# A change to a kernel

A Trainium2 kernel in raw Bass. Each change is traced through the code before it is run; then its result is given, and at the end why.

## The inputs

The reference program's inputs, by name, type and shape:

~~~text
L0_attn_hidden_states: float32 [4, 256, 512]
L0_attn_Wq: float32 [4096, 512]
L0_attn_Wk: float32 [1024, 512]
L0_attn_Wv: float32 [1024, 512]
L0_attn_Wo: float32 [512, 4096]
L0_attn_Wg: float32 [4096, 512]
L0_attn_Win: float32 [32, 512]
L0_attn_dt_bias: float32 [32]
L0_attn_A_log_bias: float32 [32]
L0_attn_gnorm_w: float32 [128]
L0_ffn_w_gate: float32 [1376, 512]
L0_ffn_w_up: float32 [1376, 512]
L0_ffn_w_down: float32 [512, 1376]
L0_c: float32 [4, 512]
L0_wmod: float32 [512, 3072]
~~~

## The kernel

This version passes the check below. Parts that the changes do not touch are left out, as marked.

~~~python
from contextlib import ExitStack
import concourse.bass as bass
from concourse import mybir
ALU = mybir.AluOpType
ACT = mybir.ActivationFunctionType
F32 = mybir.dt.float32
F32R = mybir.dt.float32r
P = 128
B, L, HID = 4, 256, 512
H, KVH, D = 32, 8, 128
CHUNK = 128
INTER = 1376
EPS = 1e-5
GRP = H // KVH
KT = HID // P
NT = B * L // P
CPB = L // CHUNK
IT = -(-INTER // P)
HALF = B * L // 2
assert CHUNK == P and D == P and CPB == 2 and HALF == 512 and GRP == 4 and NT == 8
# ... lines 21 to 31 left out
SA, CA, GA, SB, CB, GB = range(6)
# ... lines 33 to 36 left out
def three_products(pe, out, w_hi, w_lo, x_hi, x_lo, first, last):
    pe.matmul(out, w_hi, x_hi, start=first, stop=False)
    pe.matmul(out, w_hi, x_lo, start=False, stop=False)
    return pe.matmul(out, w_lo, x_hi, start=False, stop=last)
def build(nc, x_in, cT_in, wmod_in, wq_in, wg_in, wkv_in, wo_in, win_in, rows_in, gnorm_in,
          wgu_in, wd_in, cst_in, out):
    modrow = nc.dram_tensor("modrow", (2, B * HID), F32, kind="Internal").ap()
    gT_dram = nc.dram_tensor("gT_dram", (H, B * L), F32, kind="Internal").ap()
    with ExitStack() as outer:
# ... lines 46 to 51 left out
        tok = sb("tok", [P, NT, 3, H])
        modT = sb("modT", [P, 4, KT, B])
# ... lines 54 to 58 left out
        block_attention(nc, cst, x1, hT_hi, hT_lo, tok, modT, gnorm, ident, modrow, gT_dram,
                        x_in, cT_in, wmod_in, wq_in, wg_in, wkv_in, wo_in, win_in, rows_in,
                        gnorm_in, cst_in, wgu_in, norm_rows, raw_pair)
        block_ffn(nc, x1, hT_hi, hT_lo, modT, ident, modrow, wgu_in, wd_in, out, norm_rows,
                  raw_pair)
class Norm:
    def __init__(self, ctx, nc, tag, rows, x1, hT_hi, hT_lo, shift, scale, ident, banks,
                 in_place, hf, rows_given=False):
        def sb(name, shape, dt=F32):
            return ctx.enter_context(nc.sbuf_tensor(name + tag, shape, dt))
        def sem(name):
            return ctx.enter_context(nc.semaphore(name + tag))
        self.nc, self.x1, self.hT_hi, self.hT_lo = nc, x1, hT_hi, hT_lo
        self.shift, self.scale, self.ident = shift, scale, ident
# ... lines 73 to 85 left out
        self.turned = sem("turned")
# ... lines 87 to 96 left out
    def vector_var(self, dve, i):
        dve.wait_ge(self.mv_done, (i + 1) * NT // 2)
        self.nc.vector.tensor_scalar(self.var[:, self.half(i)], self.mv[:, self.half(i), 1], EPS, None,
                                     ALU.add).then_inc(self.var_done, 1)
    def scalar_rstd(self, act, i):
# ... lines 102 to 105 left out
        nc.scalar.activation(self.rstd[:, self.half(i)], var, ACT.Exp, scale=-0.5)\
# ... lines 107 to 109 left out
    def vector_normalise(self, dve, t):
        if t % (NT // 2) == 0 and not self.rows_given:
            dve.wait_ge(self.rstd_done, t // (NT // 2) + 1)
        if t >= 4 and not self.in_place:
            dve.wait_ge(self.turned, t - 3)
# ... lines 115 to 119 left out
    def tensor_turn(self, pe, t):
# ... lines 121 to 123 left out
        for k in range(KT):
            last = self.nc.tensor.transpose(self.bank(t)[:, k], self.xn_of(t)[:, k * P:(k + 1) * P],
                                            self.ident)
        last.then_inc(self.turned, 1)
    def scalar_modulate(self, act, t):
        b = t // CPB
        act.wait_ge(self.turned, t + 1)
        if t >= self.hf_slots:
            act.wait_ge(self.lo_done, t - self.hf_slots + 1)
        for k in range(KT):
            last = self.nc.scalar.activation(self.hf[:, t % self.hf_slots, k], self.bank(t)[:, k], ACT.Identity,
                                             bias=self.shift[:, k, b:b + 1],
                                             scale=self.scale[:, k, b:b + 1])
        last.then_inc(self.hf_done, 1)
# ... lines 138 to 148 left out
def block_attention(nc, cst, x1, hT_hi, hT_lo, tok, modT, gnorm, ident, modrow, gT_dram,
                    x_in, cT_in, wmod_in, wq_in, wg_in, wkv_in, wo_in, win_in, rows_in,
                    gnorm_in, cst_in, wgu_in, norm_rows, raw_pair):
    with ExitStack() as ctx:
        def sb(name, shape, dt=F32):
            return ctx.enter_context(nc.sbuf_tensor(name, shape, dt))
        def ps(name):
            return ctx.enter_context(nc.psum_tensor(name, [P, HALF], F32))
        def sem(name):
            return ctx.enter_context(nc.semaphore(name))
        wq_hi, wq_lo = (sb(n, [P, GRP, KT, D], F32R) for n in ("wq_hi", "wq_lo"))
        wg_hi, wg_lo = (sb(n, [P, GRP, KT, D], F32R) for n in ("wg_hi", "wg_lo"))
        wkv_hi, wkv_lo = (sb(n, [P, KT, 2 * D], F32R) for n in ("wkv_hi", "wkv_lo"))
        wo_hi, wo_lo = (sb(n, [P, GRP, HID], F32R) for n in ("wo_hi", "wo_lo"))
        raw_q, raw_g = sb("raw_q", [P, KT, D]), sb("raw_g", [P, KT, D])
        raw_kv, raw_o = raw_pair, sb("raw_o", [P, GRP, HID])
        qT = sb("qT", [P, 2, GRP, HALF])
        sg = sb("sg", [P, 2, GRP, HALF])
        dec = sb("dec", [P, 2, GRP, CPB, CHUNK])
        v_hi, v_lo = sb("v_hi", [P, 2, CPB, D], F32R), sb("v_lo", [P, 2, CPB, D], F32R)
        kT = sb("kT", [P, 2, CPB * CHUNK])
        qe = sb("qe", [P, 2, GRP, CHUNK])
        scal = sb("scal", [P, NT, 3, GRP])
        kr = sb("kr", [P, CPB, D])
        v = sb("v", [P, CPB, D])
        vw = sb("vw", [P, GRP, D])
        state = sb("state", [P, GRP, D])
        work = sb("work", [P, GRP, CHUNK])
        prob, z = work, work
        sq = work[:].rearrange("p h i -> p (h i)")
        prob_hi, prob_lo = (sb(n, [P, GRP, CHUNK], F32R) for n in ("prob_hi", "prob_lo"))
        sq_hi, sq_lo = sb("sq_hi", [P, HALF], F32R), sb("sq_lo", [P, HALF], F32R)
        rms = sb("rms", [P, HALF])
        z_hi, z_lo = sb("z_hi", [P, GRP, CHUNK], F32R), sb("z_lo", [P, GRP, CHUNK], F32R)
        sig = sb("sig", [P, HALF])
        q_cos, q_sin = sb("q_cos", [P, HALF]), sb("q_sin", [P, HALF])
        k_cos, k_sin = (q_cos[:, i * CPB * D:(i + 1) * CPB * D].rearrange("p (c d) -> p c d", c=CPB)
                        for i in range(2))
        prob_tail = sig[:].rearrange("p (h i) -> p h i", h=GRP)
        ones = sb("ones_r", [P, P], F32R)
        eps_col = sb("eps_col", [P, 1])
        future = sb("future", [P, CHUNK])
# ... lines 191 to 194 left out
        rows = vw[:, 1, 0:2 * H].rearrange("p (r h) -> p r h", r=2)
        rate = vw[:, 1, 2 * H:3 * H]
        cT, sig_c = (vw[:, 2, i * KT * B:(i + 1) * KT * B] for i in range(2))
        z1, za, zs, zs2, zq, gdec = (
            raw_o[:, i // 2, i % 2 * NT * H:(i % 2 + 1) * NT * H].rearrange("p (t h) -> p t h", h=H)
            for i in range(6))
        zT = gT = [sq[0:H], rms[0:H]]
        tri = state[:, 0]
        hf = dec[:, 1].rearrange("p (s h) c i -> p s (h c) i", s=2)
        wmod = {SA: qT[:, 1], CA: sg[:, 1]}
        mod_rows = sg[0:B, 0, 0:2]
        ps_rows = {SA: ps_q[0:B], CA: ps_g[0:B]}
        ps_modT = ps_o[:, 0:2 * KT * B].rearrange("p (m k b) -> p m k b", m=2, k=KT)
        ps_z, ps_glast = (ps_o[:, i * NT * H:(i + 1) * NT * H].rearrange("p (t h) -> p t h", h=H)
                          for i in range(2))
        ps_zT = ps_gT = [ps_st, ps_ss]
        wmod[GA] = raw_o
# ... lines 212 to 218 stand in the diff
        gmag = q_cos[0:B]
        ps_rows.update({GA: ps_q[0:B], GB: ps_g[0:B], SB: ps_kv[0:B], CB: ps_q[0:B]})
        ps_late_modT = ps_q[:, 0:2 * KT * B].rearrange("p (m k b) -> p m k b", m=2, k=KT)
        grow, x_again = raw_o, [qT[:, 0], sg[:, 0]]
        norm = Norm(ctx, nc, "1", norm_rows, x1, hT_hi, hT_lo, modT[:, 0], modT[:, 1], ident,
                    [ps_s, ps_y, ps_st, ps_ss], True, hf)
        norm2 = Norm(ctx, nc, "2", norm_rows, x1, None, None, None, None, None, None, True, None)
        cosT = cst[:, C_COST:C_COST + L].unsqueeze(1).broadcast_to([P, 2, L])
        sinT = cst[:, C_SINT:C_SINT + L].unsqueeze(1).broadcast_to([P, 2, L])
        cos_k = cst[:, C_COS:C_COS + L].rearrange("p (c d) -> p c d", c=CPB)
        sin_k = cst[:, C_SIN:C_SIN + L].rearrange("p (c d) -> p c d", c=CPB)
        wh_loaded = sem("wh_loaded")
# ... lines 231 to 246 left out
        ss_ready = sem("ss_ready")
# ... lines 248 to 262 left out
        expg_done = sem("expg_done")
        mask_done = sem("mask_done")
# ... lines 265 to 276 left out
        lnss_done = sem("lnss_done")
# ... lines 278 to 282 left out
        future_done = sem("future_done")
# ... lines 284 to 295 left out
        mod_turned = sem("mod_turned")
# ... lines 297 to 303 left out
        exp_done = sem("exp_done")
        cum_ready = sem("cum_ready")
        gT_ready = sem("gT_ready")
        gT_copied = sem("gT_copied")
        gT_stored = sem("gT_stored")
        gates_ready = sem("gates_ready")
        guard = sem("guard")
# ... lines 311 to 331 left out
        def scale_sum(engine, who, t):
            engine.tensor_tensor(x1[:, t], x1[:, t], grow[:, t // CPB], ALU.mult)\
                .then_inc(scaled[who], 1)
        def add_x(engine, queue, who, t, n):
            queue.wait_ge(scaled[who], n + 1)
            queue.wait_ge(xa_loaded[t // 4], 16)
            engine.tensor_tensor(x1[:, t], x1[:, t], x_again[t // 4][:, t % 4], ALU.add)\
                .then_inc(residual[who], 1)
        @block.sync
        def _(sp):
            def load_mod(m):
                if m == GB:
                    for k in range(KT):
                        sp.dma_start(wmod[m][k], wmod_in[m][:, k]).then_inc(mod_loaded[m], 16)
                else:
                    sp.dma_start(wmod[m][:], wmod_in[m]).then_inc(mod_loaded[m], 16)
# ... lines 348 to 360 left out
            def load_dec(g, b):
                bn = (b + 1) % B
                src = gT_dram[group_slice(g, b, GRP), bn * L:(bn + 1) * L]
                sp.dma_start(dec[:, bn % 2].rearrange("p h c i -> p h (c i)"),
                             src.partition_broadcast(P)).then_inc(dec_loaded, 16)
            sp.dma_start(cT, cT_in).then_inc(c_loaded, 16)
            for half, m in enumerate((SA, CA)):
                load_mod(m)
                a = half * NT // 2
                sp.dma_start(x1[:, a:a + NT // 2], x_in[a:a + NT // 2].rearrange("t p n -> p t n"))\
                    .then_inc(x_loaded[half], 16)
            load_kv(0)
            load_head(0, 0, True)
# ... lines 374 to 384 stand in the diff
                if t % 2 == 0 and next_batch:
                    sp.wait_ge(prob_done, g * 8 + (t + 1))
                    load_dec(g, t // 2)
                if next_group and t < GRP:
                    load_head(g + 1, t)
                if next_group and t == 1:
                    sp.wait_ge(wo_split, g + 2)
                    load_o(g + 1)
                if next_group and t == 2:
                    sp.wait_ge(kv_split, g + 1)
                    load_kv(g + 1)
                if not next_group and t == 1:
                    sp.wait_ge(wo_split, KVH + 1)
                    load_mod(GA)
                    load_mod(GB)
            def tail(g, t):
# ... lines 401 to 408 stand in the diff
                sp.dma_start(modrow[i].rearrange("(b n) -> b n", b=B), gates[i])\
                    .then_inc(rows_stored, 16)
            store_gate(0)
            sp.wait_ge(rows_stored, 16)
            sp.dma_start(grow[:].rearrange("p b n -> p (b n)"),
                         modrow[0].partition_broadcast(P)).then_inc(ga_loaded, 16)
            for i in range(2):
                sp.wait_ge(rows_ready, 4 + i)
                a = i * NT // 2
                sp.dma_start(x_again[i], x_in[a:a + NT // 2].rearrange("t p n -> p t n"))\
                    .then_inc(xa_loaded[i], 16)
            sp.wait_ge(rows_ready, 6)
# ... lines 421 to 425 left out
        def _(pe):
            def q_block(g, t, first=False):
# ... lines 428 to 432 left out
                for k in range(KT):
                    cut = slice(half * HALF, (half + 1) * HALF)
                    last = three_products(nc.tensor, ps_q[:], wq_hi[:, j, k], wq_lo[:, j, k],
                                          hT_hi[:, k, cut], hT_lo[:, k, cut], k == 0, k == KT - 1)
                last.then_inc(q_ready, 1)
            def g_block(g, t, k_from, k_to, first=False):
# ... lines 439 to 441 left out
                for k in range(k_from, k_to):
                    cut = slice(half * HALF, (half + 1) * HALF)
                    last = three_products(nc.tensor, ps_g[:], wg_hi[:, j, k], wg_lo[:, j, k],
                                          hT_hi[:, k, cut], hT_lo[:, k, cut], k == 0, k == KT - 1)
                if k_to == KT:
                    last.then_inc(g_ready, 1)
            def kv_batch(g, b):
# ... lines 449 to 453 left out
                for c in range(CPB):
                    cut = slice((bn * CPB + c) * P, (bn * CPB + c + 1) * P)
                    for k in range(KT):
                        last = three_products(nc.tensor, ps_kv[:, c * 2 * D:(c + 1) * 2 * D],
                                              hT_hi[:, k, cut], hT_lo[:, k, cut],
                                              wkv_hi[:, k], wkv_lo[:, k], k == 0, k == KT - 1)
                last.then_inc(kv_ready, 1)
            def k_turn(g, b):
                pe.wait_ge(kr_done, g * 4 + (b + 2))
                pe.wait_ge(v_done, g * 4 + (b + 2))
                for c in range(CPB):
                    last = nc.tensor.transpose(ps_kv[:, c * P:(c + 1) * P], kr[:, c], ident)
                last.then_inc(kt_ready, 1)
            def out_product(g, t):
# ... lines 468 to 471 left out
                for h in range(GRP):
                    last = three_products(nc.tensor, ps_o[:], z_hi[:, h], z_lo[:, h],
                                          wo_hi[:, h], wo_lo[:, h], h == 0, h == GRP - 1)
                last.then_inc(o_ready, 1)
            def weights(m, k):
                return wmod[m][k] if m == GB else wmod[m][:, k]
            def mod_row(m):
                pe.wait_ge(mod_loaded[m], 16 * KT if m == GB else 16)
                for k in range(KT):
                    last = nc.tensor.matmul(ps_rows[m], silu_c[:, k * B:(k + 1) * B], weights(m, k),
                                            start=k == 0, stop=k == KT - 1)
                last.then_inc(rows_ready, 1)
            def mod_turn(dest, source, count):
                pe.wait_ge(rows_copied, count)
                for i in range(2):
                    for k in range(KT):
                        last = nc.tensor.transpose(dest[:, i, k], source[:, i, k * P:(k + 1) * P],
                                                   ident[0:B, 0:B])
                last.then_inc(mod_turned, 1)
            def softplus_argument():
                for i in range(2):
                    for k in range(KT):
                        cut = slice(i * HALF, (i + 1) * HALF)
                        last = three_products(nc.tensor, ps_zT[i][:], win_hi[:, k], win_lo[:, k],
                                              hT_hi[:, k, cut], hT_lo[:, k, cut], k == 0, k == KT - 1)
                    last.then_inc(zT_ready, 1)
            def softplus_turn():
                for t in range(NT):
                    if t % 4 == 0:
                        pe.wait_ge(zT_copied, t // 4 + 1)
                    last = nc.tensor.transpose(ps_z[:, t], zT[t // 4][:, t % 4 * P:(t % 4 + 1) * P],
                                               ident[0:H, 0:H])
                last.then_inc(z_ready, 1)
# ... lines 505 to 519 stand in the diff
            pe.wait_ge(cst_loaded, 16)
            norm.tensor_turn(pe, 0)
            mod_turn(ps_modT, mod_rows, 2)
            for t in range(1, 6):
                norm.tensor_turn(pe, t)
            pe.wait_ge(norm.lo_done, CPB)
            kv_batch(0, -1)
            norm.tensor_turn(pe, 6)
            norm.tensor_turn(pe, 7)
            pe.wait_ge(norm.lo_done, NT // 2)
            q_block(0, -4, True)
            g_block(0, -4, 0, KT, True)
# ... lines 532 to 544 left out
            def scores(g, t):
# ... lines 546 to 548 left out
                nc.tensor.matmul(ps_s[:].rearrange("p (h i) -> p h i", h=GRP),
                                 kT[:, b % 2, c * P:(c + 1) * P], qT[:, half, :, rows_of(t)],
                                 start=True, stop=True).then_inc(s_ready, 1)
            def y_product(g, t):
                b, c = t // 2, t % 2
                if c == 1:
                    pe.wait_ge(qe_done, g * 4 + (b + 1))
                    pe.wait_ge(state_done, g * 4 + (b + 1))
                    for h in range(GRP):
# ... lines 558 to 564 left out
            def chunk_state(g, b):
                pe.wait_ge(vw_done, g * 4 + (b + 1))
                nc.tensor.matmul(ps_st[:].rearrange("p (h e) -> p h e", h=GRP), kr[:, 0],
# ... lines 568 to 592 left out
            def tail(g, t):
                b, c = t // 2, t % 2
                if t == 4:
                    scores(g, t)
                    mod_row(GA)
                    out_product(g, t)
                if c == 1:
                    pe.wait_ge(prob_done, g * 8 + (t + 1))
                y_product(g, t)
                if c == 0:
                    chunk_state(g, b)
                    scores(g, t + 1)
                if t == 4:
                    kv_batch(g, b)
                else:
# ... lines 608 to 613 stand in the diff
                if t == 5:
                    scores(g, t + 1)
                if t > 4:
# ... lines 617 to 625 stand in the diff
            out_product(KVH - 1, NT)
        @block.scalar
        def _(act):
            def swap(g, t, first=False):
                act.wait_ge(q_ready, g * 8 + (t + 5))
                if not first:
                    act.wait_ge(rope_done, g * 8 + (t + 4))
                nc.scalar.activation(q_sin[0:64], ps_q[64:128, :], ACT.Copy)
                nc.scalar.activation(q_sin[64:128], ps_q[0:64, :], ACT.Copy).then_inc(swap_done, 1)
            def exp_gate(g, t):
                act.wait_ge(g_ready, g * 8 + (t + 5))
                nc.scalar.activation(sig[:], ps_g[:], ACT.Exp, scale=-1.0).then_inc(esig_done, 1)
            def sigmoid(g, t):
# ... lines 639 to 641 left out
                nc.scalar.activation(sig[:], sig[:], ACT.Exp, scale=-1.0).then_inc(sig_done, 1)
            def exp_g(g, b):
                par = (b + 1) % 2
                act.wait_ge(dec_loaded, g * 64 + 16 * (b + 2))
                nc.scalar.activation(qe[:, par], dec[:, par, :, 1], ACT.Exp).then_inc(expg_done, 1)
            def decays(g, t):
                bn, c = t // 2 % B, t % 2
                if c == 0:
                    act.wait_ge(mask_done, g * 4 + (t // 2 + 1))
                    act.wait_ge(scal_done, g * 4 + (t // 2 + 1))
                for h in range(GRP):
                    cell = dec[:, bn % 2, h, c]
                    last = nc.scalar.activation(cell, cell, ACT.Exp,
                                                bias=scal[:, bn * CPB + c, 0, h:h + 1])
                last.then_inc(dec_done, 1)
            def copy_v(g, b):
# ... lines 658 to 660 left out
                ps_v = ps_kv[:].rearrange("p (c d) -> p c d", c=CPB)[:, :, D:2 * D]
                nc.scalar.activation(v[:], ps_v, ACT.Copy)
                nc.scalar.activation(v_hi[:, (b + 1) % 2], ps_v, ACT.Copy).then_inc(v_done, 1)
            def copy_kT(g, b):
                act.wait_ge(kt_ready, g * 4 + (b + 2))
                nc.scalar.activation(kT[:, (b + 1) % 2], ps_kv[:, 0:CPB * P], ACT.Copy)\
# ... lines 667 to 669 left out
            act.dma_start(tri, cst_in[:, C_TRI:C_END]).then_inc(small_loaded, 16)
# ... lines 671 to 674 left out
            nc.scalar.activation(sig_c, cT, ACT.Exp, scale=-1.0).then_inc(sigc_done, 1)
            norm.scalar_rstd(act, 0)
            for i, m in enumerate((SA, CA)):
                act.wait_ge(rows_ready, i + 1)
                nc.scalar.activation(mod_rows[:, i], ps_rows[m], ACT.Copy).then_inc(rows_copied, 1)
            act.wait_ge(small_loaded, 64)
            nc.scalar.activation(rate, rows[:, 1], ACT.Exp).then_inc(rate_done, 1)
            act.wait_ge(modT_done, 2)
            for t in range(NT):
                if t == 1:
                    norm.scalar_rstd(act, 1)
                norm.scalar_modulate(act, t)
            for t in range(-4, 0):
# ... lines 688 to 700 stand in the diff
                    for i in range(2):
                        act.wait_ge(zT_ready, i + 1)
                        nc.scalar.activation(zT[i], ps_zT[i][0:H], ACT.Copy).then_inc(zT_copied, 1)
                    act.wait_ge(chain, CHAIN_ABS)
                    nc.scalar.activation(za, za, ACT.Exp, scale=-1.0).then_inc(exp_done, 1)
# ... lines 706 to 713 stand in the diff
                    act.wait_ge(zlo_done, g * 8 + (t + 1))
                act.wait_ge(y_ready, g * 8 + (t + 1))
                nc.scalar.activation(sq, ps_y[:], ACT.Square).then_inc(sq_done, 1)
                nc.scalar.activation(sq_hi[:], ps_y[:], ACT.Square).then_inc(sqhi_done, 1)
            def copy_state(g, b):
                act.wait_ge(st_ready, g * 4 + (b + 1))
                nc.scalar.activation(state[:].rearrange("p h e -> p (h e)"), ps_st[:], ACT.Copy)\
                    .then_inc(state_done, 1)
            def inverse_rms(g, t):
                act.wait_ge(ss_ready, g * 8 + (t + 1))
                nc.scalar.activation(rms[:], ps_ss[:], ACT.Ln, bias=eps_col[:], scale=1.0 / D)\
                    .then_inc(lnss_done, 1)
                act.wait_ge(lnss_done, g * 8 + (t + 1))
                nc.scalar.activation(rms[:], rms[:], ACT.Exp, scale=-0.5).then_inc(rms_done, 1)
            def split_prob_hi(g, t):
                act.wait_ge(prob_done, g * 8 + (t + 1))
                nc.scalar.activation(prob_hi[:], prob[:], ACT.Copy).then_inc(phi_done, 1)
            def split_z_hi(g, t):
                act.wait_ge(z_done, g * 8 + (t + 1))
                nc.scalar.activation(z_hi[:], z[:], ACT.Copy).then_inc(zhi_done, 1)
            def step(g, t, project, next_batch, next_group):
# ... lines 735 to 742 left out
                decays(g, t + 1)
# ... lines 744 to 747 left out
                if c == 0:
                    copy_v(g, b)
                    exp_g(g, b)
            def tail(g, t):
                b, c = t // 2, t % 2
                if c == 0:
                    decays(g, t + 1)
                squares(g, t, True)
                if t == 5:
                    copy_kT(g, b)
                    decays(g, t + 1)
                if c == 0:
                    copy_state(g, b)
                if t == 4:
                    copy_v(g, b)
                    exp_g(g, b)
                inverse_rms(g, t)
# ... lines 765 to 773 stand in the diff
            norm2.scalar_rstd(act, 1)
        @block.vector
        def _(dve):
            def split_head_hi(g, j):
                dve.wait_ge(wh_loaded, g * 128 + 32 * (j + 1))
                split_hi(nc.vector, wq_hi[:, j], raw_q[:])
                split_hi(nc.vector, wg_hi[:, j], raw_g[:]).then_inc(wh_hi_done, 1)
            def split_head_lo_g(g, j):
                dve.wait_ge(wh_hi_done, g * 4 + (j + 1))
                split_lo(nc.vector, wg_lo[:, j], raw_g[:], wg_hi[:, j])
            def split_head_lo_q(g, j):
                split_lo(nc.vector, wq_lo[:, j], raw_q[:], wq_hi[:, j]).then_inc(wh_split, 1)
# ... lines 786 to 801 left out
            def copy_scalars(g, b, first=False):
                t0 = (b + 1) % B * CPB
                if first:
                    dve.wait_ge(chain, CHAIN_END)
                nc.vector.tensor_copy(scal[:, t0:t0 + CPB],
                                      tok[:, t0:t0 + CPB, :, group_slice(g, b, GRP)])\
                    .then_inc(scal_done, 1)
            def rotate_k(g, b, t=0):
                ps_k = ps_kv[:].rearrange("p (c d) -> p c d", c=CPB)
# ... lines 811 to 819 left out
                nc.vector.tensor_tensor(kr[:], k_cos, k_sin, ALU.add)\
# ... lines 821 to 828 left out
            def rotate_q_add(g, t):
# ... lines 830 to 832 left out
                nc.vector.tensor_tensor(qT[:, half, j], q_cos[:], q_sin[:], ALU.add)\
# ... lines 834 to 837 left out
            def gate(g, t):
                half, j = (t // 4 + 1) % 2, t % 4
                dve.wait_ge(sig_done, g * 8 + (t + 5))
                nc.vector.scalar_tensor_tensor(sg[:, half, j], ps_g[:], gnorm[:], sig[:],
                                               ALU.mult, ALU.mult).then_inc(sg_done, 1)
            def add_out(g, t):
                dve.wait_ge(o_ready, g * 8 + (t + 1))
                nc.vector.tensor_tensor(x1[:, (t - 1) % NT], x1[:, (t - 1) % NT], ps_o[:], ALU.add)\
                    .then_inc(sums_done, 1)
            def softplus_before_exp():
                dve.wait_ge(z_ready, 1)
                nc.vector.tensor_tensor(z1, ps_z, rows[:, 0].unsqueeze(1).broadcast_to([P, NT, H]),
                                        ALU.add).then_inc(chain, 1)
# ... lines 851 to 854 left out
            def softplus_argument_of_series():
                dve.wait_ge(exp_done, 1)
                nc.vector.tensor_scalar(zs2, za, 2.0, None, ALU.add).then_inc(chain, 1)
# ... lines 858 to 863 left out
            def softplus_series(part):
# ... lines 865 to 868 left out
                for n in range(INNER) if part == 0 else range(INNER, len(SERIES)):
                    odd = SERIES[n]
                    nc.vector.scalar_tensor_tensor(zq, zq, 1.0 / odd, zs2, ALU.add, ALU.mult)\
                        .then_inc(chain, 1)
                    dve.wait_ge(chain, CHAIN_SQUARE + 2 + n)
            def decay_rates():
                nc.vector.scalar_tensor_tensor(zq, zq, 1.0, zs, ALU.add, ALU.mult).then_inc(chain, 1)
                nc.vector.tensor_scalar(z1, z1, 0.0, None, ALU.max).then_inc(chain, 1)
                dve.wait_ge(chain, CHAIN_G - 2)
                nc.vector.scalar_tensor_tensor(tok[:, :, 1], zq, 2.0, z1, ALU.mult, ALU.add)\
# ... lines 879 to 881 left out
                nc.vector.scalar_tensor_tensor(gdec, tok[:, :, 1], -1.0,
                                               rate.unsqueeze(1).broadcast_to([P, NT, H]),
                                               ALU.mult, ALU.mult).then_inc(chain, 1)
            def chunk_end():
                dve.wait_ge(cum_ready, 1)
                dve.wait_ge(exp_done, 2)
                nc.vector.tensor_tensor(zs, ps_glast, tok[:, :, 0], ALU.add).then_inc(chain, 1)
            def state_weight():
                dve.wait_ge(exp_done, 3)
                nc.vector.tensor_tensor(tok[:, :, 2], zs, tok[:, :, 1], ALU.mult).then_inc(chain, 1)
            def guard_gate(i):
                row = ps_rows[(GA, GB)[i]]
                dve.wait_ge(rows_ready, 3 if i == 0 else 6)
                if i == 0:
                    dve.wait_ge(rope_done, H * 2)
                else:
                    dve.wait_ge(guard, GUARD_END)
                nc.vector.tensor_scalar(gmag, row, -1.0, None, ALU.mult).then_inc(guard, 1)
                dve.wait_ge(guard, GUARD_END * i + 1)
                nc.vector.tensor_tensor(gmag, gmag, row, ALU.max)
                nc.vector.tensor_scalar(gates[i], row, 0.0, 2.0, ALU.is_ge, ALU.mult).then_inc(guard, 1)
                dve.wait_ge(guard, GUARD_END * i + 2)
                nc.vector.tensor_scalar(gates[i], gates[i], -1.0, None, ALU.add).then_inc(guard, 1)
                dve.wait_ge(guard, GUARD_END * i + 3)
                nc.vector.scalar_tensor_tensor(gates[i], gmag, 0.25, gates[i], ALU.max, ALU.mult)\
                    .then_inc(guard, 1)
            dve.wait_ge(sigc_done, 1)
            nc.vector.tensor_scalar(sig_c, sig_c, 1.0, None, ALU.add).then_inc(siluc_done, 1)
# ... lines 910 to 916 left out
            norm.vector_var(dve, 0)
# ... lines 918 to 922 left out
            dve.wait_ge(mod_turned, 1)
            nc.vector.tensor_copy(modT[:, 0], ps_modT[:, 0]).then_inc(modT_done, 1)
            nc.vector.tensor_scalar(modT[:, 1], ps_modT[:, 1], 1.0, None, ALU.add).then_inc(modT_done, 1)
            norm.vector_stats(dve, 6)
            norm.vector_stats(dve, 7)
            norm.vector_var(dve, 1)
# ... lines 929 to 942 left out
                    dve.wait_ge(small_loaded, 64)
                    split_hi(nc.vector, win_hi, win).then_inc(win_split, 1)
                    dve.wait_ge(win_split, 1)
                    split_lo(nc.vector, win_lo, win, win_hi).then_inc(win_split, 1)
            dve.wait_ge(tables_loaded, 16)
            dve.wait_ge(win_split, 2)
            rotate_k(0, -1)
            for t in range(-4, 0):
                rotate_q_cos(0, t)
                if t == -4:
                    rotate_q_add(0, t)
                    split_head(0, 1)
# ... lines 955 to 960 stand in the diff
                if t == -3:
                    softplus_series(0)
                if t < -1:
                    gate(0, t)
                if t == -4:
                    split_head(0, 2)
                    softplus_before_exp()
                if t == -3:
                    softplus_series(1)
                    decay_rates()
# ... lines 971 to 978 stand in the diff
                early = tail and t > 4
                dest = prob_tail if tail else prob
                if early:
                    dve.wait_ge(plo_done, g * 8 + t)
                elif tail:
                    dve.wait_ge(sg_done, g * 8 + 8)
                else:
                    dve.wait_ge(zlo_done, g * 8 + (t + 1))
                dve.wait_ge(s_ready, g * 8 + (t + 1))
                dve.wait_ge(dec_done, g * 8 + (t + 1))
                for h in range(GRP):
                    last = nc.vector.scalar_tensor_tensor(
                        dest[:, h], ps_s[:, h * P:(h + 1) * P], scal[:, t, 1, h:h + 1],
                        dec[:, b % 2, h, c], ALU.mult, ALU.mult)
                last.then_inc(prob_done, 1)
# ... lines 994 to 1000 left out
            def gated_y(g, t):
# ... lines 1002 to 1006 left out
                nc.vector.tensor_tensor(z[:], ps_y[:].rearrange("p (h i) -> p h i", h=GRP),
                                        sg[:, half, :, rows_of(t)], ALU.mult).then_inc(zz_done, 1)
            def normed_z(g, t):
                dve.wait_ge(zz_done, g * 8 + (t + 1))
                dve.wait_ge(rms_done, g * 8 + (t + 1))
                nc.vector.tensor_tensor(z[:], z[:], rms[:].rearrange("p (h i) -> p h i", h=GRP),
# ... lines 1013 to 1016 left out
            def step(g, t, project, next_batch, next_group):
                b, c = t // 2, t % 2
                heads, keys = next_group and 1 <= t <= GRP, next_group and t == GRP + 1
# ... lines 1020 to 1036 left out
                if c == 0:
                    copy_scalars(g, b)
# ... lines 1039 to 1047 left out
            def tail(g, t):
                b, c = t // 2, t % 2
                if t == 4:
                    gate(g, t - 1)
                    probabilities(g, t, True)
                    split_prob_lo(g, t, True)
                    add_out(g, t)
                    guard_gate(0)
                gated_y(g, t)
                if t == 4:
                    copy_scalars(g, b)
                if t < NT - 1 and t != 5:
                    probabilities(g, t + 1, True)
                    split_prob_lo(g, t + 1, True)
                if t == 4:
# ... lines 1063 to 1071 stand in the diff
                split_z_lo(g, t)
                if t == 5:
                    probabilities(g, t + 1, True)
                    split_prob_lo(g, t + 1, True)
                if t == 6:
# ... lines 1077 to 1084 stand in the diff
                else:
                    dve.wait_ge(residual[1], tile - POOL_TILES + 1)
# ... lines 1087 to 1102 stand in the diff
                cells = dec[:, (b + 1) % 2].rearrange("p h c i -> p (h c) i")
                pool.wait_ge(expg_done, g * 4 + (b + 2))
                nc.gpsimd.tensor_tensor(cells, cells,
                                        future[:].unsqueeze(1).broadcast_to([P, GRP * CPB, CHUNK]),
                                        ALU.add).then_inc(mask_done, 1)
            def rotate_q_sin(g, t):
                pool.wait_ge(swap_done, g * 8 + (t + 5))
                q2 = q_sin[:].rearrange("p (b i) -> p b i", b=2)
                nc.gpsimd.tensor_tensor(q2, q2, sinT, ALU.mult).then_inc(qsin_done, 1)
            def weigh_v(g, b):
                bn = (b + 1) % B
                pool.wait_ge(v_done, g * 4 + (b + 2))
                split_lo(nc.gpsimd, v_lo[:, bn % 2], v[:], v_hi[:, bn % 2]).then_inc(vlo_done, 1)
                pool.wait_ge(scal_done, g * 4 + (b + 2))
                nc.gpsimd.tensor_tensor(
                    vw[:], v[:, 0].unsqueeze(1).broadcast_to([P, GRP, D]),
                    scal[:, bn * CPB, 2].unsqueeze(2).broadcast_to([P, GRP, D]), ALU.mult)\
                    .then_inc(vw_done, 1)
            def weigh_q(g, b):
                bn = (b + 1) % B
                pool.wait_ge(rope_done, g * 8 + (4 * ((b + 1) // 2) + 4))
                at = (bn % 2 * CPB + 1) * P
                nc.gpsimd.tensor_tensor(qe[:, bn % 2], qe[:, bn % 2], qT[:, bn // 2, :, at:at + P],
                                        ALU.mult).then_inc(qe_done, 1)
            nc.gpsimd.memset(eps_col[:], EPS)
            nc.gpsimd.memset(future[:], 0.0).then_inc(future_done, 1)
            nc.gpsimd.memset(ones[:].bitcast(F32), 1.0).then_inc(ones_done, 1)
            nc.gpsimd.memset(wo_hi[:].bitcast(F32), 0.0)
            nc.gpsimd.memset(wo_lo[:].bitcast(F32), 0.0).then_inc(wo_split, 1)
            nc.gpsimd.memset(z_hi[:].bitcast(F32), 0.0).then_inc(zhi_done, 1)
            nc.gpsimd.memset(z_lo[:].bitcast(F32), 0.0).then_inc(zlo_done, 1)
            pool.wait_ge(future_done, 1)
            nc.gpsimd.affine_select(out=future[:], in_=future[:], compare_op=ALU.is_ge, fill=MASKED,
                                    base=0, pattern=[[1, CHUNK]], channel_multiplier=-1)\
                .then_inc(future_done, 1)
            for t in range(NT):
                norm.pool_split_lo(pool, t)
            pool.wait_ge(tables_loaded, 16)
            for t in range(-4, 0):
                rotate_q_sin(0, t)
# ... lines 1143 to 1150 stand in the diff
                b, c = t // 2, t % 2
                if project:
                    rotate_q_sin(g, t)
                if c == 1 and next_batch:
                    weigh_v(g, b)
                    weigh_q(g, b)
                if c == 0 and next_batch:
                    mask(g, b)
            def tail(g, t):
                if t < NT - 2:
                    step(g, t, False, True, False)
            groups(pool, step, tail)
# ... lines 1163 to 1175 left out
def block_ffn(nc, x1, hT_hi, hT_lo, modT, ident, modrow, wgu_in, wd_in, out, norm_rows,
              raw_pair):
    with ExitStack() as both:
# ... lines 1179 to 1189 left out
        with ExitStack() as ctx:
            def sb(name, shape, dt=F32):
                return ctx.enter_context(nc.sbuf_tensor(name, shape, dt))
            def sem(name):
                return ctx.enter_context(nc.semaphore(name))
# ... lines 1195 to 1197 left out
            norm = Norm(ctx, nc, "2b", norm_rows, x1, hT_hi, hT_lo, modT[:, 2], modT[:, 3], ident,
                        [ctx.enter_context(nc.psum_tensor(f"ps_ln{i}", [P, HID], F32))
                         for i in range(4)], False, sb("hf", [P, 3, KT, P]), True)
            ps_g = [ctx.enter_context(nc.psum_tensor(f"ps_fg{i}", [P, HALF], F32)) for i in range(2)]
# ... lines 1202 to 1225 left out
            def _(sp):
# ... lines 1227 to 1239 left out
                for i, dest in enumerate((raw_gu, raw_pair)):
# ... lines 1241 to 1246 left out
            def _(pe):
                for t in range(NT - 2):
                    norm.tensor_turn(pe, t)
                def product(bank, s, half, u, done):
                    for k in range(KT):
                        cut = slice(half * HALF, (half + 1) * HALF)
                        cols = slice(u * P, (u + 1) * P)
                        last = three_products(nc.tensor, bank[:], w_hi[:, s, k, cols],
                                              w_lo[:, s, k, cols], hT_hi[:, k, cut],
                                              hT_lo[:, k, cut], k == 0, k == KT - 1)
                    last.then_inc(done, 1)
# ... lines 1258 to 1271 left out
            def _(act):
                for t in range(NT):
                    norm.scalar_modulate(act, t)
                def step(i, per, k, prefetch, next_split):
                    for half in range(2):
# ... lines 1277 to 1283 left out
                        nc.scalar.activation(
                            a_hi[:, bass.ds(i * per + k, 1), half * HALF:(half + 1) * HALF],
                            prod[:, half].unsqueeze(1), ACT.Copy).then_inc(ahi_done, 1)
                inner_tiles(act, step)
            @block.vector
            def _(dve):
# ... lines 1290 to 1304 left out
                def step(i, per, k, prefetch, next_split):
                    if next_split:
                        split_w(i, per, k + 1)
                    for half in range(2):
# ... lines 1309 to 1315 left out
                        split_lo(nc.vector, a_lo[:, bass.ds(i * per + k, 1), cut],
                                 prod[:, half].unsqueeze(1),
# ... lines 1318 to 1323 left out
        with ExitStack() as ctx:
            def sb(name, shape, dt=F32):
                return ctx.enter_context(nc.sbuf_tensor(name, shape, dt))
            def sem(name):
                return ctx.enter_context(nc.semaphore(name))
# ... lines 1329 to 1333 left out
            ps_d = [ctx.enter_context(nc.psum_tensor(f"ps_d{i}", [P, HID], F32)) for i in range(2)]
# ... lines 1335 to 1356 left out
            def _(act):
                for k in range(1, IT):
# ... lines 1359 to 1362 left out
                    nc.scalar.activation(d_hi(k), raw_tile(k), ACT.Copy).then_inc(dhi_done, 1)
            @block.vector
            def _(dve):
# ... lines 1366 to 1369 left out
                for t in range(NT):
# ... lines 1371 to 1373 left out
                    nc.vector.tensor_tensor(res[:, t % 2], ps_d[t % 2][:], grow[:, t // CPB], ALU.mult)\
                        .then_inc(res_scaled, 1)
                    dve.wait_ge(res_scaled, t + 1)
                    nc.vector.tensor_tensor(res[:, t % 2], res[:, t % 2], x1[:, t], ALU.add)\
                        .then_inc(res_done, 1)
            @block.tensor
            def _(pe):
                def product(t, k):
                    cut = slice(t * P, (t + 1) * P)
                    last = three_products(nc.tensor, ps_d[t % 2][:], a_hi[:, k, cut], a_lo[:, k, cut],
                                          d_hi(k), d_lo(k), k == 0, k == IT - 1)
                    if k == IT - 1:
                        last.then_inc(down_ready, 1)
# ... lines 1387 to 1404 left out
def constants():
# ... lines 1406 to 1415 left out
    cst[:, C_COS:C_COS + L] = cos.reshape(CPB, P, D).transpose(1, 0, 2).reshape(P, L)
    cst[:, C_SIN:C_SIN + L] = sin.reshape(CPB, P, D).transpose(1, 0, 2).reshape(P, L)
    return cst
def kernel(L0_attn_hidden_states, L0_attn_Wq, L0_attn_Wk, L0_attn_Wv, L0_attn_Wo, L0_attn_Wg,
# ... lines 1420 to 1432 left out
    arrays = {
# ... lines 1434 to 1439 left out
        "wo_in": f(L0_attn_Wo).reshape(HID, KVH, GRP, D).transpose(1, 3, 2, 0),
        "win_in": np.pad(f(L0_attn_Win).reshape(H, KT, P).transpose(2, 1, 0),
                         ((0, 0), (0, 0), (0, P - H))),
# ... lines 1443 to 1456 left out
~~~

## The check

Each version is built for the chip and then run in the instruction-level simulator with its race detector on. The run must end, and the outputs must be finite and agree with the reference within bounds. A version can fail by a data race, a semaphore race, a deadlock, NaN or inf, wrong values, a read of memory that it has not written, or a refusal by the build. The simulator fills memory that was never written with NaN and refuses most reads of bytes that still belong to an earlier tile.

## Change 1, to the kernel above

~~~diff
--- before.py
+++ after.py
@@ -212,7 +212,7 @@
         wmod[GB] = [raw_kv[:, 0:2].rearrange("p k d -> p (k d)"),
                     raw_kv[:, 2:4].rearrange("p k d -> p (k d)"),
                     raw_q[:].rearrange("p k d -> p (k d)"), raw_g[:].rearrange("p k d -> p (k d)")]
-        wmod[SB], wmod[CB] = qT[:, 0], sg[:, 0]
+        wmod[CB], wmod[SB] = qT[:, 0], sg[:, 0]
         late_rows = dec[0:B, 0].rearrange("p h c i -> p (h c i)")\
             .rearrange("p (m n) -> p m n", m=2)
         gates = [q_sin[0:B], tok[0:B].rearrange("p t r h -> p (t r h)")[:, 0:HID]]
@@ -374,11 +374,12 @@
             sp.dma_start(cst[:, C_COST:C_TRI], cst_in[:, C_COST:C_TRI]).then_inc(tables_loaded, 16)
             for j in range(1, GRP):
                 load_head(0, j)
-            sp.wait_ge(gT_copied, 2)
             for i in range(2):
+                sp.wait_ge(gT_copied, i + 1)
                 sp.dma_start(gT_dram[:, i * HALF:(i + 1) * HALF], gT[i]).then_inc(gT_stored, 16)
-            sp.wait_ge(gT_stored, 32)
-            load_dec(0, -1)
+                sp.wait_ge(gT_stored, 16 * (i + 1))
+                if i == 0:
+                    load_dec(0, -1)
             sp.wait_ge(chain, CHAIN_END)
             load_o(0)
             def step(g, t, project, next_batch, next_group):
@@ -401,8 +402,8 @@
                 if t == 4:
                     step(g, t, False, True, False)
                     sp.wait_ge(zz_done, g * 8 + 4)
+                    load_mod(CB)
                     load_mod(SB)
-                    load_mod(CB)
             groups(sp, step, tail)
             def store_gate(i):
                 sp.wait_ge(guard, GUARD_END * (i + 1))
@@ -505,15 +506,16 @@
             def cumulative():
                 pe.wait_ge(chain, CHAIN_G)
                 pe.wait_ge(small_loaded, 64)
+                def turned(i):
+                    for t in range(4 * i, 4 * i + 4):
+                        last = nc.tensor.matmul(ps_gT[i][0:H, t % 4 * P:(t % 4 + 1) * P], gdec[:, t],
+                                                tri, start=True, stop=True)
+                    last.then_inc(gT_ready, 1)
+                turned(0)
                 nc.tensor.matmul(ps_z, tri, gdec, start=True, stop=True)
                 nc.tensor.matmul(ps_glast, ones[:].bitcast(F32), gdec, start=True, stop=True)\
                     .then_inc(cum_ready, 1)
-                for t in range(NT):
-                    i, col = t // 4, t % 4 * P
-                    last = nc.tensor.matmul(ps_gT[i][0:H, col:col + P], gdec[:, t], tri,
-                                            start=True, stop=True)
-                    if t % 4 == 3:
-                        last.then_inc(gT_ready, 1)
+                turned(1)
             pe.wait_ge(siluc_done, 3)
             mod_row(SA)
             mod_row(CA)
@@ -608,6 +610,8 @@
                     pe.wait_ge(lnss_done, g * 8 + t)
                 if t == 5:
                     k_turn(g, b)
+                    pe.wait_ge(guard, 2)
+                    mod_row(CB)
                 if t == 7:
                     mod_row(GB)
                 square_sum(g, t)
@@ -617,9 +621,6 @@
                     out_product(g, t)
                 if t == 5:
                     mod_row(SB)
-                if t == 6:
-                    pe.wait_ge(guard, 2)
-                    mod_row(CB)
                 if t == 7:
                     mod_turn(ps_late_modT, late_rows, 4)
             groups(pe, step, tail)
@@ -688,13 +689,19 @@
                 if t == -4:
                     copy_v(0, -1)
                 swap(0, t, t == -4)
+                if t == -1:
+                    exp_g(0, -1)
                 exp_gate(0, t)
                 if t == -2:
-                    act.wait_ge(cum_ready, 1)
-                    nc.scalar.activation(tok[:, :, 0], ps_z, ACT.Copy, scale=-1.0).then_inc(exp_done, 1)
                     for i in range(2):
                         act.wait_ge(gT_ready, i + 1)
                         nc.scalar.activation(gT[i], ps_gT[i][0:H], ACT.Copy).then_inc(gT_copied, 1)
+                        if i == 0:
+                            act.wait_ge(cum_ready, 1)
+                            nc.scalar.activation(tok[:, :, 0], ps_z, ACT.Copy, scale=-1.0)\
+                                .then_inc(exp_done, 1)
+                if t == -1:
+                    decays(0, 0)
                 sigmoid(0, t)
                 if t == -4:
                     copy_kT(0, -1)
@@ -706,8 +713,6 @@
                 if t == -2:
                     act.wait_ge(chain, CHAIN_DIFF)
                     nc.scalar.activation(zs, zs, ACT.Exp).then_inc(exp_done, 1)
-            exp_g(0, -1)
-            decays(0, 0)
             act.wait_ge(ones_done, 1)
             def squares(g, t, tail=False):
                 if tail:
@@ -765,9 +770,9 @@
                 act.wait_ge(o_ready, g * 8 + (t + 1))
                 split_z_hi(g, t)
                 if t == 6:
-                    for i, m in enumerate((SB, CB)):
+                    for i, m in enumerate((CB, SB)):
                         act.wait_ge(rows_ready, 4 + i)
-                        nc.scalar.activation(late_rows[:, i], ps_rows[m], ACT.Copy)\
+                        nc.scalar.activation(late_rows[:, 1 - i], ps_rows[m], ACT.Copy)\
                             .then_inc(rows_copied, 1)
             groups(act, step, tail)
             norm2.scalar_rstd(act, 0)
@@ -955,6 +960,15 @@
                 if t == -3:
                     softplus_argument_of_series()
                     rotate_q_add(0, t)
+                if t == -1:
+                    dve.wait_ge(expg_done, 1)
+                    dve.wait_ge(future_done, 2)
+                    cells = dec[:, 0].rearrange("p h c i -> p (h c) i")
+                    nc.vector.tensor_tensor(cells, cells,
+                                            future[:].unsqueeze(1).broadcast_to([P, GRP * CPB, CHUNK]),
+                                            ALU.add).then_inc(mask_done, 1)
+                    state_weight()
+                    copy_scalars(0, -1, True)
                 if t >= -2:
                     rotate_q_add(0, t)
                 cap(0, t)
@@ -971,8 +985,6 @@
                     split_head(0, 3)
                 if t == -2:
                     chunk_end()
-            state_weight()
-            copy_scalars(0, -1, True)
             dve.wait_ge(zeros_done, 1)
             def probabilities(g, t, tail=False):
                 b, c = t // 2, t % 2
@@ -1063,9 +1075,7 @@
                     dve.wait_ge(guard, GUARD_END)
                     rotate_k(g, b, t)
                 if t == 7:
-                    stats_of(3)
-                    norm2.vector_var(dve, 0)
-                    stats_of(4)
+                    guard_gate(1)
                 normed_z(g, t)
                 if t > 4:
                     add_out(g, t)
@@ -1077,8 +1087,10 @@
                     for tile in range(3):
                         stats_of(tile)
                 if t == 7:
+                    stats_of(3)
+                    norm2.vector_var(dve, 0)
+                    stats_of(4)
                     stats_of(5)
-                    guard_gate(1)
             def stats_of(tile):
                 if tile < POOL_TILES:
                     dve.wait_ge(residual[0], tile + 1)
@@ -1087,16 +1099,16 @@
                 norm2.vector_stats(dve, tile)
             groups(dve, step, tail)
             dve.wait_ge(ga_loaded, 16)
+            dve.wait_ge(mod_turned, 2)
+            nc.vector.tensor_copy(modT[:, 2], ps_late_modT[:, 0])
+            nc.vector.tensor_scalar(modT[:, 3], ps_late_modT[:, 1], 1.0, None, ALU.add)
+            stats_of(NT - 2)
             add_out(KVH - 1, NT)
             dve.wait_ge(sums_done, KVH * NT + 1)
             scale_sum(nc.vector, 1, NT - 1)
             add_x(nc.vector, dve, 1, NT - 1, 0)
-            stats_of(NT - 2)
             stats_of(NT - 1)
             norm2.vector_var(dve, 1)
-            dve.wait_ge(mod_turned, 2)
-            nc.vector.tensor_copy(modT[:, 2], ps_late_modT[:, 0])
-            nc.vector.tensor_scalar(modT[:, 3], ps_late_modT[:, 1], 1.0, None, ALU.add)
         @block.gpsimd
         def _(pool):
             def mask(g, b):
@@ -1143,8 +1155,6 @@
                 if t == -4:
                     pool.wait_ge(norm.turned, NT)
                     nc.gpsimd.memset(x1[:], 0.0).then_inc(zeros_done, 1)
-            pool.wait_ge(future_done, 2)
-            mask(0, -1)
             weigh_v(0, -1)
             weigh_q(0, -1)
             def step(g, t, project, next_batch, next_group):
~~~

### Trace

1. Hunks in order.
 - `wmod`: CB takes `qT[:, 0]`, SB takes `sg[:, 0]`.
 - sync start: each half of `gT` is stored after its own `gT_copied`, and `load_dec(0, -1)` moves between the two stores.
 - sync tail: CB is loaded before SB.
 - `cumulative`: `turned(0)`, then `ps_z`/`ps_glast`, then `turned(1)`.
 - tensor tail: `mod_row(CB)` moves from t=6 to t=5, ahead of SB.
 - scalar start: `exp_g(0, -1)` and `decays(0, 0)` move into t=-1; the `gT[0]` copy precedes the `tok` copy.
 - scalar tail: the row copies run CB, SB into `late_rows[:, 1 - i]`.
 - vector start: mask, `state_weight` and `copy_scalars` move into t=-1.
 - vector tail and end: `guard_gate(1)` comes earlier, stats later, and `modT` and `stats_of(6)` precede the last `add_out`.
 - pool: the `future_done` wait and `mask(0, -1)` are removed.

2. Late rows. Is the `rows_ready` count still matched to the right matrix? SA=1, CA=2, GA=3 (t=4), CB=4 and SB=5 (t=5), GB=6 (t=7). Scalar waits 4 for CB and writes `late_rows[:, 1]`; it waits 5 for SB and writes index 0. The transposes therefore put shift in `ps_late_modT[:, 0]` and scale in index 1, as `modT[:, 2]` and `modT[:, 3]` need. Sync reloads `x_again[0]` = `qT[:, 0]` after 4, when CB has read it, and `x_again[1]` = `sg[:, 0]` after 5, when SB has read it. The relabelling of `wmod` is what keeps this right.

3. `ps_q` at t=5. GA's row sits there until the guard has read it. The two reads that follow the first increment precede or carry increment 2, and `pe.wait_ge(guard, 2)` moved with `mod_row(CB)`. Vector also waits `GUARD_END` before `rotate_k`, whose `kr_done` gates `k_turn`, just before CB. CB's load needs `zz_done` 4 and the tail-4 `prob_done`, neither of which needs PE's t=5. No cycle appears here.

4. `late_rows` aliases `dec[0:B, 0]`. Could CB's earlier readiness let the copy overwrite decays of t=5? Scalar still reaches it after `split_z_hi(g, 6)`, which waits `z_done` for t=6. Vector made t=5's probabilities earlier than that, so the copy stays behind the reader.

5. `guard_gate(1)` at t=7 waits `rows_ready` 6. PE issues `mod_row(GB)` before `square_sum(7)`, and the wait printed just above it needs only t=6's `lnss_done`. Nothing there needs t=7's `normed_z`. `q_cos` was last used by `rotate_k`, and `tok` was last read by `copy_scalars` at t=4, both earlier on vector. The later stats wait on the same residuals as before. `stats_of(6)` needs tile 6's sum, which `add_out(g, 7)` has already made; pool's exact wait for that tile is left out. `mod_turned` 2 comes from PE at t=7, ahead of the last out product, so reading `ps_late_modT` earlier is ordered.

6. `cumulative`. Increments run `gT_ready` 1, `cum_ready` 1, `gT_ready` 2, and scalar waits in the same order. `ps_st` held z, already copied before `softplus_turn` read `zT`. Overwriting `sq` as `gT[0]` follows PE's `gT_ready`, and the Trainium skill's TensorE page states that MATMULs complete in program order. Vector reads `ps_glast` after `exp_done` 2, so the two readers of bank `ps_o` do not meet. `exp_done` remains 1 for `za`, 2 for `tok`, 3 for `zs`.

7. First mask. Scalar at t=-1: `swap` needs `rope_done` 3, given by vector at t=-2. `exp_g` needs `dec_loaded` 16, then `expg_done` becomes 1. Vector masks, `state_weight` uses `exp_done` 3 from scalar's t=-2, and `copy_scalars` raises `scal_done`. Scalar's `exp_gate` does not wait for these, and `decays(0, 0)` does. Vector's `cap` comes after them. The loop closes without deadlock.

8. Pool lost two waits. Does `weigh_q(0, -1)` still see `qe` complete? `weigh_v` waits `scal_done` 1, which vector raises only after waiting `expg_done` 1, so yes. Does `mask(0, 0)` still see all of `future`? It waits `expg_done` 2; scalar raises that after `decays(0, 0)` saw `mask_done` 1, which followed vector's `future_done` 2. That chain also orders pool's first `mask_done` increment behind vector's, so no wait can be met by the wrong one.

9. Stores. `load_dec(0, -1)` reads batch 0, columns 0 to 255, inside the first store's 0 to 511, after `gT_stored` 16. The second store writes columns 512 to 1023, and `gT_stored` has only one DMA in flight at a time. Later loads follow the wait for 32.

10. Does the second store finish reading `gT[1]` = `rms[0:H]` before `inverse_rms(0, 0)` overwrites it? Previously `dec_loaded` 16 implied `gT_stored` 32; now it implies 16 only. After waiting 32, sync issues `load_o(0)` and later `load_dec(0, 0)`. The `dec_loaded` 32 wait is in scalar's `exp_g(0, 0)`, the last statement of `step`, so it comes too late to cover an earlier rms write. The possible cover is the split of `wo`: it waits for `load_o(0)`, and if vector does it before the work that feeds `square_sum(0, 0)`, `ss_ready` carries the order. Those lines are left out, so the edge is neither shown nor excluded.

11. The gate and softplus neighbours: `sig` passes from `exp_gate` to `cap` to `sigmoid` as before, and `decays` between them touches only `dec` and `scal`. `load_o(0)` still waits `CHAIN_END`, after `state_weight` has read `zs` in `raw_o`.

12. Weighing: the printed lines show the counts, aliases and removed waits holding. The riskiest access is the write of `rms` behind the second `gT` store, whose ordering depends on unprinted placement of the `wo` split; if that is late, the failure is a data race. The pool's reads, the other danger, close through `scal_done` and `expg_done`. The forecast leans narrowly to a pass.

Verdict before the run: it passes the check (chance of passing: 56 in 100).

### Result

The version failed with a data race.

~~~text
RaceCondition: Single-core race (core 0)
WRITE(rms) without proper synchronization with prior op READ(rms) that updates gT_stored to 32, but this WRITE only waited on gT_stored >= 16. The prior op is SDMA packets on HWDGE queue of SP (qSPDynamicHW) engines 0,1,2,3,4,5,6,7,8,9,10,11,12,13,14,15 (#17 on engine 0).
Prior Instruction I-75 :  SP DMACopy wait:S[gT_copied]>=2 out=[dt.float32@gT_dram_set+512:[[1024, 32], [1, 512]]] in=[dt.float32@rms_set:[[512, 32], [1, 512]]] queue=qSPDynamicHW mode=Copy oob_is_err=True cce_op=AluOpType.bypass single_packet=False ant_dge_precooked=True  update:S[gT_stored]+=16
Current Instruction I-1753 : ACT Activation wait:S[ss_ready]>=R[Activation_tmp_1727] out=[dt.float32@rms_set:[[512, 128], [1, 512]]] in=[dt.float32@ps_ss_set:[[512, 128], [1, 512]], dt.float32@eps_col_set:[[1, 128], [1, 1]], 0.0078125, 0] func=ActivationFunctionType.Ln  update:S[lnss_done]++1
~~~

## Trying a fix

Step 10 found it: I-75 is the second `gT` store, still reading `rms[0:H]`, and I-1753 is the `Ln` in `inverse_rms`, ordered only behind `gT_stored` 16. Scalar, the writer, needs its own wait for 32; holding `load_dec(0, -1)` back would undo the intended early load.

~~~diff
--- before.py
+++ after.py
@@ -715,4 +715,5 @@
                     nc.scalar.activation(zs, zs, ACT.Exp).then_inc(exp_done, 1)
             act.wait_ge(ones_done, 1)
+            act.wait_ge(gT_stored, 32)
             def squares(g, t, tail=False):
                 if tail:
~~~

Scalar enters its groups only after both stores complete, so every later write of `rms` follows the read. The second store needs `gT_copied` 2, which scalar raised at t=-2, and sync needs nothing from scalar's groups before issuing it, so no cycle forms. The first store on `sq` is already covered by `dec_loaded`. What remains is a fault hidden in the reordered tail: its printed counts for `rows_ready`, `guard` and `late_rows` match, but some waits are left out. Chance of passing: 85 in 100.

The patched version passed the check.

The pass confirms that `act.wait_ge(gT_stored, 32)` cures the reported fault and that no further one showed in the check; it was not run on a chip. The wait need not be scalar's own, as the try has it: a wait for 32 on another engine, whose later signal scalar waits for before the `Ln`, would give the same order. The wait stands before all of scalar's group work, so it also orders the work ahead of the first `inverse_rms` behind the second store, which the reported fault did not need. `load_dec(0, -1)` keeps its early place. The change's other hunks were not tested alone.

## Why change 1 failed

An engine's write over a DMA's source must be ordered behind that DMA's read. The DMA's semaphore gives that order at its full count, waited for by the writer or handed on to it; the Trainium skill's DMA page states that only the full count means that all data has landed. The message finds the write ordered only behind 16, where this store raises `gT_stored` to 32. Before the change, `sp.wait_ge(gT_stored, 32)` ahead of the first `load_dec` gave scalar that order, through `dec_loaded` 16. On a chip nothing would keep the write behind the read; much work separates them, so whether wrong decays would result is not settled (not run).

The trace in hindsight. Step 10 asked the right question and stated the loss exactly. It then left a possible replacement through the `wo` split open, with no printed edge behind it, and step 12 turned that into a narrow pass. The first run shows that no such cover held.

The old edge was visibly removed, and step 10 itself placed the next `dec_loaded` wait too late. Nothing printed supplied another edge from 32 to scalar, which should have put the forecast on a failure by a data race.

Step 12's sentence that "the printed lines show the counts, aliases and removed waits holding" is false for this alias and contradicts step 10. Step 9 is correct about DRAM columns and counts, but it covers only the `gT_dram` side of the store; the SBUF source side is the one that failed. The pool suspicions closed through `scal_done` and `expg_done` in step 8, and the patched version passed with the pool's lines untouched.

To carry over. When a wait or signal that carried a DMA's completion to another engine is moved or removed, find every later writer of the DMA's source and every later access to its destination, and name the wait, or the chain of waits, that still orders each behind that DMA.
